# A change to a kernel

A Trainium2 kernel in raw Bass. Each change is traced through the code before it is run; then its result is given, and at the end why.

## The inputs

From the reference program:

~~~python
kernel_name = 'mk_early_fusion_d1_tok_img768_r4_1a9aac'
~~~

The reference program's inputs, by name, type and shape:

~~~text
x: float32 [2, 3, 64, 64]
txt: float32 [2, 128, 192]
L0_tok_W0: float32 [64, 48]
L0_tok_b0: float32 [64]
L0_tok_W1: float32 [64, 192]
L0_tok_b1: float32 [64]
L0_tok_W2: float32 [64, 768]
L0_tok_b2: float32 [64]
L0_tok_Wf: float32 [192, 192]
L0_tok_bf: float32 [192]
L0_tok_idx0: int32 [4096]
L0_tok_idx1: int32 [1024]
L0_tok_idx2: int32 [256]
L0_attn_w_qkv: float32 [192, 576]
L0_attn_b_qkv: float32 [576]
L0_attn_w_out: float32 [192, 192]
L0_attn_b_out: float32 [192]
L0_ffn_w_router: float32 [4, 192]
L0_ffn_gamma1: float32 [192]
L0_ffn_beta1: float32 [192]
L0_ffn_w1: float32 [1344, 192]
L0_ffn_b1: float32 [1344]
L0_ffn_w2: float32 [384, 960]
L0_ffn_b2: float32 [384]
~~~

## The kernel

This version passes the check below. Parts that the changes do not touch are left out, as marked.

~~~python
from contextlib import ExitStack
import numpy as np
import concourse.bass as bass
from concourse import mybir
F32 = mybir.dt.float32
F32R = mybir.dt.float32r
BF16 = mybir.dt.bfloat16
U32 = mybir.dt.uint32
ALU = mybir.AluOpType
ACT = mybir.ActivationFunctionType
AX_X = mybir.AxisListType.X
P = 128
B = 2
IMG = 64
CH = 3
GP = 16
EMBED = 64
D = 192
D2 = D - P
IMG_TOK = 256
TXT_TOK = 128
SEQ = IMG_TOK + TXT_TOK
TOK = B * SEQ
NT = TOK // P
TB = SEQ // P
# ... lines 26 to 29 left out
HEADS = B * H
GROUP = 4
GROUPS = HEADS // GROUP
STEPS = HEADS // 2
AHEAD = 4
LAST = STEPS + 1
PROBS = 8
VS = 32
# ... lines 38 to 62 stand in the diff
CAP = SEQ // 2
ORDER = (2, 5, 0, 3, 1, 4)
BLOCKS = [0, 24, 48, 96, 192]
KC = MT + 2
SMALL = 512 + E * P + D + 1
FIRST = (("eye", P), ("qkv_a", 3 * D), ("qkv_b", 3 * D))
LATER = (("interp1", 512), ("pick", 16), ("small", SMALL), ("w1", 2 * EMBED), ("w2", 8 * EMBED), ("w0", B * 96), ("tok_bias", 3),
         ("wf", 3 * D), ("b0", P))
EXPERTS = (("wout_a", D), ("wout_b", D), ("wr_a", E), ("wr_b", E), ("gb_a", 2), ("gb_b", 2), ("fc1_a", MLP), ("fc1_b", MLP))
# ... lines 72 to 104 left out
def ring_uses():
    uses = []
    for slot in range(-AHEAD * TB, END):
        step, i = divmod(slot, TB)
        if step + AHEAD < STEPS:
            uses.append(("S", step + AHEAD, i))
        if maxima_due(step, i) is not None:
            uses.append(("M", maxima_due(step, i)))
        if output_due(step, i) is not None:
            uses.append(("O", output_due(step, i)))
    return uses
def group_due(slot, first):
    g, rest = divmod(slot - first, 2 * TB)
    return g if rest == 0 and 0 <= g < GROUPS - 1 else None
def maxima_due(step, i):
    slot = step * TB + i + 2 * (AHEAD - 2)
    return slot // (2 * TB) if slot % (2 * TB) == 0 and 0 <= slot < GROUPS * 2 * TB else None
def values_due(step, i):
    slot = step * TB + i
# ... lines 124 to 127 left out
    return (GROUPS - 1, kt) if 0 <= kt < TB else None
def copy_due(step, i):
    slot = step * TB + i
    return GROUPS - 1 if slot == STEPS * TB + 2 else group_due(slot, 2 * TB + 4)
def output_due(step, i):
    slot = step * TB + i
    return GROUPS - 1 if slot == STEPS * TB + 2 else group_due(slot, 4 * TB)
def norm_due(step, i):
    slot = step * TB + i
    return GROUPS - 1 if slot == STEPS * TB + 2 else group_due(slot, 4 * TB + 1)
def turn_order():
    order = [("in", t) for t in range(NT)]
    for b in range(B):
        order += [("A0", b), ("X", b), ("Y", b)]
    return order + [("A1", b) for b in range(B)]
def early_fusion(nc, rows0, rows1, rows2, index, txt, first, later, experts, halves, second, out):
# ... lines 144 to 150 stand in the diff
            return ctx.enter_context(nc.sbuf_tensor(name, shape, dt))
        def sem(name):
            return ctx.enter_context(nc.semaphore(name))
        psum = ctx.enter_context(nc.psum_tensor("psum", [P, 8, 512], F32))
        first_sb = sb("first_sb", [P, width(FIRST)])
# ... lines 156 to 181 left out
        wqkv_b = of_first("qkv_b", D2 + 1)
        wout_a = of_experts("wout_a")
        wout_b = of_experts("wout_b", D2 + 1)
        wr_a = of_experts("wr_a")
        wr_b = of_experts("wr_b", D2)
        gb_a = of_experts("gb_a")
        gb_b = of_experts("gb_b", D2)
        fc1_a = of_experts("fc1_a")
        fc1_b = of_experts("fc1_b", D2 + 1)
        fc2_sb = sb("fc2_sb", [P, KC, D])
        gelu = sb("gelu", [P, MT, TOK])
# ... lines 193 to 204 left out
        fc2_b = gelu[:, 4:MT, :].rearrange("p c n -> p (c n)").rearrange("p (c d) -> p c d", c=KC)
        hid = sb("hid", [P, NT, D])
        xn = sb("xn", [P, NT, D])
# ... lines 208 to 214 left out
        x_a = sb("x_a", [P, TOK])
        x_b = sb("x_b", [D2 + 1, TOK])
# ... lines 217 to 227 left out
        att_a = sb("att_a", [P, TOK])
        att_b = sb("att_b", [D2 + 1, TOK])
        y0 = att
        xf_a, xf_b = att_a, att_b
# ... lines 232 to 246 left out
        weight_d = xn
        acc = hid
        mlp = y0
        gate_all = gelu[:, 0:E, :].rearrange("p c (b n) -> p b c n", b=B)
        z = y0
# ... lines 252 to 259 left out
        got0 = [sem(f"got0_{part}") for part in range(2)]
# ... lines 261 to 266 left out
        image_copied = sem("image_copied")
        v_done = sem("v_done")
        v_copied = sem("v_copied")
# ... lines 270 to 281 left out
        turned = sem("turned")
# ... lines 283 to 286 left out
        stack_ready = sem("stack_ready")
# ... lines 288 to 292 left out
        rows_in = [[sem(f"rows_in_{n}_{layer}") for n in range(GROUPS)] for layer in range(2)]
# ... lines 294 to 300 left out
        hid_ready = sem("hid_ready")
# ... lines 302 to 308 left out
        gate_all_ready = sem("gate_all_ready")
# ... lines 310 to 316 left out
        gelu_ready = sem("gelu_ready")
        weight_ready = sem("weight_ready")
        mlp_done = sem("mlp_done")
        mlp_copied = sem("mlp_copied")
# ... lines 321 to 324 left out
        stored = sem("stored")
        block = ctx.enter_context(nc.Block())
        def tile_count(layer, pair, i, a):
            return (layer * STEPS + pair) * 2 * TB + 2 * i + a + 1
        def slot_count(layer, pair, i):
            return (layer * STEPS + pair) * TB + i + 1
        def v_bank(layer, t):
            if layer == 0 and t == NT - 1:
                return 7
            return 2 + layer * (t % 2)
        def qk_bank(layer, t):
            return 4 if layer == 0 and t == NT - 1 else t % 2
        @block.sync
        def _(sp):
            sp.dma_start(ix[:], index).then_inc(in_idx, 16)
            sp.dma_start(hid[:, TB - 1:NT:TB, :], txt.rearrange("p (b d) -> p b d", b=B)).then_inc(in_txt, 16)
            sp.dma_start(first_sb[:], first).then_inc(in_qkv, 16)
            sp.dma_start(later_sb[:], later).then_inc(in_tok, 16)
            sp.wait_ge(got0[0], GP * 16)
# ... lines 344 to 348 left out
            for layer in range(2):
                for g in range(GROUPS):
                    sp.wait_ge(rows_ready, layer * GROUPS + g + 1)
# ... lines 352 to 363 left out
        def _(pool):
            pool.memset(x_b[D2:D2 + 1, :], 1.0).then_inc(ones_ready, 1)
            pool.wait_ge(ones_ready, 1)
            pool.memset(att_b[D2:D2 + 1, :], 1.0).then_inc(ones_ready, 1)
# ... lines 368 to 383 left out
            for j in range(32):
                gather(gat0[:, j, :], rows0, ix0[:, j:j + 1], got0[j // GP])
# ... lines 386 to 389 left out
            for t in range(NT):
                pool.wait_ge(mlp_copied, t + 1)
# ... lines 392 to 395 left out
        def _(pe):
            mm = nc.tensor.matmul
            def fold_pixels():
                pe.wait_ge(in_tok, 16)
                pe.wait_ge(turned, 2)
# ... lines 401 to 426 left out
            def image_base(gt):
                if gt:
                    pe.wait_ge(image_copied, gt)
                mm(psum[:, 3, 0:B * D], b0_sb[:], wf_sb[:, 0:1, :].to_broadcast([EMBED + 1, B, D]), start=True, stop=False)
                for b in range(B):
                    tok = slice((2 * b + gt) * P, (2 * b + gt + 1) * P)
                    at = psum[:, 3, b * D:(b + 1) * D]
# ... lines 434 to 442 stand in the diff
                pe.wait_ge(ev_level, 5 + gt)
                mm(psum[:, 3, 0:B * D], turned0[:, gt, :], w0f[:], start=False, stop=True).then_inc(image_done, 1)
            def turn(src, t, bank, done):
                nc.tensor.transpose(psum[:, bank, 0:P], src[:, t, 0:P], eye)
                nc.tensor.transpose(psum[0:D2, bank, P:2 * P], src[:, t, P:D], eye).then_inc(done, 1)
            def stack_copied(n, u):
                if u == 1:
                    pe.wait_ge(stack_ready_v, n + 1)
                else:
                    pe.wait_ge(stack_ready, 2 * n + (u > 0) + 1)
            def stack(layer, t, u):
                if layer * NT + t >= 1:
                    stack_copied(layer * NT + t - 1, u)
                if layer == 0 and t == NT - 1 and u == 2:
                    pe.wait_ge(v_copied, NT)
                for i in range(4):
                    c = 4 * u + i
                    nat = (nat_q, nat_k)[c // PAIRS]
                    pair = c % PAIRS
                    last = nc.tensor.transpose(
                        psum[:, 5 + u, i * P:(i + 1) * P],
                        nat[:, t % 2, 2 * pair:2 * pair + 2, :], eye)
                last.then_inc(stack_psum, 1)
# ... lines 466 to 470 left out
            def turn_input(t):
                pe.wait_ge(xn_ready, t + 1)
                if t >= 1:
                    pe.wait_ge(turned, t)
                if t >= 4:
                    pe.wait_ge(ev_level, 6)
                turn(xn, ORDER[t], 4, pe_turn)
            def project_tile(layer, t):
                n = layer * NT + t
                if layer == 0:
                    pe.wait_ge(turned, t + 1)
                else:
# ... lines 483 to 493 stand in the diff
                mm(psum[:, bank, 0:D], x_b[:, tok], wqkv_b[:, 2 * D:3 * D], start=False, stop=True).then_inc(v_done, 1)
                if t >= 2:
                    pe.wait_ge(high_ready, 2 * (n - 1))
                    pe.wait_ge(low_ready, n - 1)
                mm(psum[:, qk_bank(layer, t), 0:2 * D], x_a[:, tok], wqkv_a[:, 0:2 * D], start=True, stop=False)
                mm(psum[:, qk_bank(layer, t), 0:2 * D], x_b[:, tok], wqkv_b[:, 0:2 * D], start=False, stop=True).then_inc(qkv_done, 1)
            def project_text():
                turn_input(0)
                turn_input(1)
                project_tile(0, 0)
                project_tile(0, 1)
                fold_pixels()
            def project_images():
                turn_input(2)
                turn_input(3)
                project_tile(0, 2)
                project_tile(0, 3)
                image_base(1)
                stacks(0, 2)
# ... lines 513 to 524 stand in the diff
                    project_tile(1, t)
                    stacks(1, t - 1)
                stacks(1, NT - 1)
            def keep_clock(bank):
                mm(psum[:, bank, 0:256], eye, later_sb[:, 0:256], start=True, stop=True)
            def feed_forward_down(t, chunks):
# ... lines 531 to 538 stand in the diff
                if chunks[-1] == MT - 1:
                    last.then_inc(mlp_done, 1)
            def turn_lump(src, b, banks):
                for p in range(TB):
                    t = b * TB + p
                    nc.tensor.transpose(psum[:, banks[0], p * P:(p + 1) * P], src[:, t, 0:P], eye)
                    last = nc.tensor.transpose(psum[0:D2, banks[1], p * P:(p + 1) * P], src[:, t, P:D], eye)
# ... lines 546 to 555 stand in the diff
                    t = b * TB + p
                    tok = slice(t * P, (t + 1) * P)
                    at = psum[:, LOGIT_BANK[b], p * E:(p + 1) * E]
                    mm(at, xf_a[:, tok], wr_a[:], start=True, stop=False)
                    last = mm(at, xf_b[0:D2, tok], wr_b[:], start=False, stop=True)
# ... lines 561 to 568 left out
            def spread_gate(b, e):
                pe.wait_ge(gate_rows_ready, b + 1)
                n = b * E + e
                if e >= 2:
                    pe.wait_ge(gate_all_ready, n - 1)
                mm(psum[:, SPREAD_BANKS[b][e % 2], 0:SEQ], spread[:, e, :], gate_rows[:, TB * b:TB * (b + 1), :],
                   start=True, stop=True).then_inc(spread_done, 1)
            def count(b, n):
                pe.wait_ge(beats_ready, b * E * TB + n + 1)
                e = n // TB
                mm(psum[0:E, COUNT_BANK[b], 0:SEQ], pick_col[:, 7 - e:7 - e + E], beats[:, n % 4, :],
# ... lines 580 to 590 stand in the diff
                              start=True, stop=True)
                last.then_inc(chosen_psum, 1)
            def feed_forward_up(b, f):
                n = b * MT + f
                pe.wait_ge(hin_ready, b + 1)
                if n >= 2:
                    pe.wait_ge(gelu_ready, n - 1)
                if n == MT:
                    pe.wait_ge(weight_ready, 1)
                tok = slice(b * SEQ, (b + 1) * SEQ)
                mm(psum[:, 4 + n % 2, 0:SEQ], fc1_a[:, f * P:(f + 1) * P], x_a[:, tok], start=True, stop=False)
                mm(psum[:, 4 + n % 2, 0:SEQ], fc1_b[:, f * P:(f + 1) * P], x_b[:, tok],
                   start=False, stop=True).then_inc(fc1_done, 1)
            def attention(layer):
                def free_ring_bank(use):
# ... lines 606 to 608 left out
                    if layer == 0 and use[0] == "O" and use[1] >= GROUPS - 2:
                        pe.wait_ge(turned, turn_at["Y", 0] + 1)
# ... lines 611 to 613 left out
                    elif before[0] == "O":
                        pe.wait_ge(norm_ready, layer * GROUPS + before[1] + 1)
                    else:
                        pe.wait_ge(rows_ready, layer * GROUPS + before[1] + 1)
                def scores_for_max(pair, qt):
                    b, p = divmod(pair, PAIRS)
                    free_ring_bank(("S", pair, qt))
                    for a in range(2):
                        rows = slice(SLOT * a, SLOT * a + 3 * HD)
                        mm(psum[:, bank_of["S", pair, qt] + a, 0:SEQ],
                           q_t[rows, p, b * SEQ + qt * P:b * SEQ + (qt + 1) * P],
                           k_t[rows, p, b * SEQ:(b + 1) * SEQ], start=True, stop=True).then_inc(s1_done, 1)
                def turn_maxima(g):
                    free_ring_bank(("M", g))
                    pe.wait_ge(max_ready, slot_count(layer, 2 * g + 1, TB - 1))
                    for qt in range(TB):
                        last = nc.tensor.transpose(psum[0:GROUP, bank_of["M", g], qt * P:(qt + 1) * P],
                                                   neg_max[:, g % 3, qt, :], eye)
                    last.then_inc(rows_psum, 1)
                def scores_for_exp(pair, kt):
# ... lines 634 to 636 left out
                    for a in range(2):
# ... lines 638 to 641 left out
                        if layer == 1 and pair == kt == a == 0:
                            pe.wait_ge(gelu_ready, B * MT)
                            pe.wait_ge(mlp_copied, NT)
                        mm(psum[:, 4 + n % SCORES, 0:SEQ], k_t[rows, p, b * SEQ + kt * P:b * SEQ + (kt + 1) * P],
                           q_t[rows, p, b * SEQ:(b + 1) * SEQ], start=True, stop=True).then_inc(s2_done, 1)
                def weigh_values(g, kt):
                    b, h0 = divmod(g * GROUP, H)
                    if kt == 0 and g >= 1:
                        pe.wait_ge(out_t_ready, layer * GROUPS + g)
# ... lines 651 to 656 left out
                def turn_output(g):
                    free_ring_bank(("O", g))
                    pe.wait_ge(out_t_ready, layer * GROUPS + g + 1)
                    for qt in range(TB):
                        last = nc.tensor.transpose(psum[:, bank_of["O", g], qt * P:(qt + 1) * P],
                                                   out_t[:, g % 2, qt * P:(qt + 1) * P], eye)
                    last.then_inc(out_done, 1)
                def turn_attention(b):
                    pe.wait_ge(norm_ready, layer * GROUPS + (b + 1) * GROUPS // B)
# ... lines 666 to 669 left out
                    turn_lump(att, b, TURN_BANKS[b])
                def project_output(b, lump):
                    w_a, w_b, done = ((wout_a[:], wout_b[:], proj_done),
                                      (fc2_sb[:, MT, :], fc2_sb[0:D2 + 1, MT + 1, :], fc2_done))[layer]
                    pe.wait_ge(turned, turn_at[f"A{layer}", b] + 1)
                    first, end = LUMPS[lump]
                    for p in range(first, end):
                        tok = slice((b * TB + p) * P, (b * TB + p + 1) * P)
                        at = psum[:, TURN_BANKS[b][lump], (p - first) * D:(p - first + 1) * D]
                        mm(at, att_a[:, tok], w_a, start=True, stop=False)
                        last = mm(at, att_b[:, tok], w_b, start=False, stop=True)
                    last.then_inc(done, 1)
                if layer == 1:
                    feed_forward_up(1, 0)
                tiles = NT * (layer + 1) - (layer == 0)
                pe.wait_ge(stack_ready, 2 * tiles)
                pe.wait_ge(stack_ready_v, tiles)
                for slot in range(-AHEAD * TB, END):
                    step, i = divmod(slot, TB)
                    ahead = slot + AHEAD * TB
                    if 0 <= step < STEPS:
                        scores_for_exp(step, i)
                    if step + AHEAD < STEPS:
                        scores_for_max(step + AHEAD, i)
                    if maxima_due(step, i) is not None:
# ... lines 695 to 702 stand in the diff
                    if layer == 0 and LATE_SLOT <= ahead < LATE_SLOT + 3:
                        stack(0, NT - 1, ahead - LATE_SLOT)
                    if layer == 0 and ahead == FILL_SLOT:
                        pe.wait_ge(stack_ready, 2 * NT)
                        pe.wait_ge(stack_ready_v, NT)
                    if step == 0 or layer == 0 and FILL_SLOT <= ahead < AHEAD * TB:
                        keep_clock(7)
                    if layer == 1 and 1 <= ahead < MT:
                        feed_forward_up(1, ahead)
                    if layer == 1 and MT <= ahead < AHEAD * TB:
                        t, part_of = divmod(ahead - MT, 2)
                        feed_forward_down(TB + t, range(part_of * MT // 2, (part_of + 1) * MT // 2))
# ... lines 715 to 728 left out
                    if layer == 0 and slot == Y_SLOT:
                        pe.wait_ge(norm_ready, GROUPS - 2)
                        pe.wait_ge(rows_ready, GROUPS)
                        turn_expert(0)
                    if layer == 0 and slot == ROUTE_SLOT:
                        logits(0)
                turn_attention(1)
# ... lines 736 to 742 stand in the diff
            pe.wait_ge(in_qkv, 16)
            pe.wait_ge(ones_ready, 2)
            project_text()
            coarse_levels()
            image_base(0)
            turn_image(0)
            image_pixels(0)
            stacks(0, 0)
            stacks(0, 1)
# ... lines 752 to 782 stand in the diff
            attention(1)
        @block.scalar
        def _(act):
            def copy_folded():
                act.wait_ge(folded, 1)
                act.activation(w0f[:], psum[0:96, 4, 0:B * D].rearrange("p (b d) -> p b d", b=B), ACT.Copy)
            def coarse_levels():
                act.wait_ge(pe_tok, 1)
                act.activation(turned2[:], psum[0:96, 1, 0:B * P].rearrange("p (b j g) -> p j b g", b=B, j=8),
                               ACT.Copy).then_inc(ev_level, 1)
                act.wait_ge(pe_tok, 2)
                act.activation(level1_t[:], psum[0:EMBED, 2, 0:P], ACT.Identity, bias=tok_bias_sb[:, 1:2]).then_inc(ev_level, 1)
                act.activation(level2_t[:], psum[0:EMBED, 4, 0:32], ACT.Identity, bias=tok_bias_sb[:, 2:3]).then_inc(ev_level, 1)
                act.wait_ge(pe_tok, 3)
                act.activation(level2[:], psum[0:32, 1, 0:D], ACT.Copy).then_inc(ev_level, 1)
# ... lines 798 to 800 left out
            def turned_image(gt):
                act.wait_ge(image_turned, gt + 1)
                act.activation(turned0[:, gt, :], psum[0:96, 4, 0:P], ACT.Copy).then_inc(ev_level, 1)
            def copy_turned(kind, t, bank, dst_a, dst_b):
                tile = ORDER[t] if kind == "in" else t
                tok = slice(tile * P, (tile + 1) * P)
                act.wait_ge(pe_turn, turn_at[kind, t] + 1)
# ... lines 808 to 822 stand in the diff
                g = gate[:, b * TB:(b + 1) * TB]
                act.activation(g, g, ACT.Exp).then_inc(exp4_ready, 1)
            def copy_gate_rows(b):
                act.wait_ge(parts_psum, b + 1)
                act.activation(gate_rows[:, b * TB:(b + 1) * TB],
                               psum[0:3 * E, ROW_BANK[b], 0:TB * P // 2].bitcast(BF16).rearrange("p (t b) -> p t b", b=P),
                               ACT.Copy).then_inc(gate_rows_ready, 1)
            def copy_gate_all(b, e):
                act.wait_ge(spread_done, b * E + e + 1)
                act.activation(gate_all[:, b, e, :], psum[:, SPREAD_BANKS[b][e % 2], 0:SEQ], ACT.Copy).then_inc(gate_all_ready, 1)
            def gelus(b, f):
                n = b * MT + f
                act.wait_ge(fc1_done, n + 1)
                act.activation(gelu[:, f, b * SEQ:(b + 1) * SEQ], psum[:, 4 + n % 2, 0:SEQ], ACT.Gelu).then_inc(gelu_ready, 1)
            def copy_stack(layer, t, u):
# ... lines 838 to 840 left out
                act.activation((q_t if u == 0 else k_t)[:, pair:pair + 4, tile * P:(tile + 1) * P],
                               psum[:, 5 + u, :].rearrange("p (a b) -> p a b", b=P), ACT.Copy).then_inc(stack_ready, 1)
            def copy_middle_stack(t):
                tile = ORDER[t]
                act.wait_ge(stack_psum, 3 * t + 2)
                for dst, pair, i in ((q_t, 4, 0), (k_t, 0, 2)):
                    last = act.activation(dst[:, pair:pair + 2, tile * P:(tile + 1) * P],
                                          psum[:, 6, i * P:(i + 2) * P].rearrange("p (a b) -> p a b", b=P), ACT.Copy)
# ... lines 849 to 852 left out
            def high_parts(layer, t):
                n = layer * NT + t
                act.wait_ge(qkv_done, n + 1)
                if n == 0:
                    act.wait_ge(consts_ready, 1)
                if n >= 2:
                    act.wait_ge(stack_psum, 3 * (n - 1))
                src = psum[:, qk_bank(layer, t), 0:2 * D].rearrange("p (s h d) -> p s h d", s=2, h=H)
                for s, nat, slots in ((0, nat_q, (0, 2)), (1, nat_k, (0, 1))):
                    dst = nat[:, t % 2].bitcast(F32R)
                    for slot in slots:
                        last = act.activation(dst[:, :, slot * HD:(slot + 1) * HD], src[:, s], ACT.Copy)
                    last.then_inc(high_ready, 1)
            def copy_input(t):
                copy_turned("in", t, 4, x_a, x_b)
            def project_text():
                copy_input(0)
                copy_input(1)
                high_parts(0, 0)
                high_parts(0, 1)
                copy_folded()
            def project_images():
                copy_input(2)
                copy_input(3)
                high_parts(0, 2)
                high_parts(0, 3)
                stacks(0, 2)
                turned_image(1)
                stacks(0, 3)
# ... lines 882 to 893 stand in the diff
                    stacks(1, t - 1)
                stacks(1, NT - 1)
            def attention(layer):
                if layer == 1:
                    gelus(1, 0)
                for slot in range(-AHEAD * TB, END):
                    step, i = divmod(slot, TB)
                    ahead = slot + AHEAD * TB
                    if 0 <= step < STEPS:
                        for a in range(2):
                            n = tile_count(layer, step, i, a) - 1
                            head = 2 * step + a
                            act.wait_ge(s2_done, n + 1)
                            if layer * HEADS + head >= PROBS and i == 0:
# ... lines 908 to 915 stand in the diff
                        copy_stack(0, NT - 1, 2)
                    if maxima_due(step, i) is not None:
                        g = maxima_due(step, i)
                        act.wait_ge(rows_psum, layer * GROUPS + g + 1)
                        if g >= 2:
                            act.wait_ge(rows_in[layer][g - 2], 16 * GROUP // 2)
                        elif layer:
                            act.wait_ge(rows_in[0][GROUPS - 2 + g], 16 * GROUP // 2)
                        act.activation(max_row[:, g % 2, :], psum[0:GROUP, bank_of["M", g], 0:SEQ],
                                       ACT.Copy).then_inc(rows_ready, 1)
                    if layer == 1 and 1 <= ahead < MT:
                        gelus(1, ahead)
                    if layer == 1 and MT <= ahead < AHEAD * TB and (ahead - MT) % 2:
                        copy_down(TB + (ahead - MT) // 2)
                    if copy_due(step, i) is not None:
                        g = copy_due(step, i)
                        act.wait_ge(av_done, layer * GROUPS + g + 1)
                        act.activation(out_t[:, g % 2, :], psum[0:GROUP * VS, 7, 0:SEQ], ACT.Copy).then_inc(out_t_ready, 1)
                    if slot == TURN_SLOT:
                        copy_lump(f"A{layer}", 0)
                    if layer == 0 and slot == X_SLOT:
                        copy_lump("X", 0)
                    if layer == 0 and slot == Y_SLOT:
                        copy_expert_input(0)
                    if layer == 0 and slot == ROUTE_SLOT:
# ... lines 941 to 949 left out
            turned_image(0)
            spread_of_image()
            stacks(0, 0)
            stacks(0, 1)
            project_images()
# ... lines 955 to 975 stand in the diff
            attention(1)
        @block.vector
        def _(dve):
            chain = [0]
            def link(instruction):
# ... lines 981 to 988 left out
            def image_norm(gt):
                tiles = range(gt, NT, TB)
                dve.wait_ge(image_done, gt + 1)
                for b in range(B):
                    last = dve.bn_stats(stats[:, TB * b + gt, :], psum[:, 3, b * D:(b + 1) * D])
                link(last)
                settle(tiles)
                dve.tensor_copy(hid[:, gt:NT:TB, :], psum[:, 3, 0:B * D].rearrange("p (b d) -> p b d", b=B)).then_inc(image_copied, 1)
                dve.wait_ge(image_copied, gt + 1)
                if gt == 0:
                    middle_stack(0, 0)
                    root_of_image()
                normalised(gt, hid, xn, xn_ready, tiles)
# ... lines 1002 to 1027 left out
            def of_lump(b, lump):
                first, end = LUMPS[lump]
                return (slice(b * TB + first, b * TB + end),
                        psum[:, TURN_BANKS[b][lump], 0:(end - first) * D].rearrange("p (t d) -> p t d", d=D))
            def add_residual(b, lump):
                tiles, projected = of_lump(b, lump)
                dve.wait_ge(proj_done, 2 * b + lump + 1)
                dve.tensor_tensor(hid[:, tiles, :], projected, hid[:, tiles, :], ALU.add).then_inc(hid_ready, 1)
            def moments_of_sum(b):
                dve.wait_ge(hid_ready, 2 * (b + 1))
                moments(hid, range(b * TB, (b + 1) * TB), 2)
            def both_norms(b):
                tiles = range(b * TB, (b + 1) * TB)
                normalised(2 + b, hid, xn, xn_ready, tiles)
                normalised(2 + b, hid, y0, y_ready, tiles, 1)
            def add_normalised(b):
                tiles = slice(b * TB, (b + 1) * TB)
                dve.wait_ge(y_ready, (b + 1) * TB)
                dve.tensor_tensor(acc[:, tiles], hid[:, tiles], xn[:, tiles], ALU.add).then_inc(sum_ready, 1)
# ... lines 1047 to 1051 left out
            def middle_stack(layer, t):
                tile = ORDER[t] if layer == 0 else t
                n = 3 * (layer * NT + t) + 1
                dve.wait_ge(stack_psum, n + 1)
                for dst, pair, i in ((q_t, 4, 0), (k_t, 0, 2)):
                    last = dve.tensor_copy(dst[:, pair:pair + 2, tile * P:(tile + 1) * P],
                                           psum[:, 6, i * P:(i + 2) * P].rearrange("p (a b) -> p a b", b=P))
                last.then_inc(stack_ready_v, 1)
            def low_parts(layer, t):
                n = layer * NT + t
                dve.wait_ge(v_done, n + 1)
                v = psum[:, v_bank(layer, t), 0:D].rearrange("p (h d) -> p h d", d=HD)
                dve.tensor_copy(v_sb[:, ORDER[t] if layer == 0 else t, :, 0:HD], v).then_inc(v_copied, 1)
                dve.wait_ge(high_ready, 2 * (n + 1))
                bank = psum[:, qk_bank(layer, t), 0:2 * D].rearrange("p (s h d) -> p s h d", s=2, h=H)
                dve.tensor_tensor(nat_q[:, t % 2, :, HD:2 * HD].bitcast(F32R), bank[:, 0], nat_q[:, t % 2, :, 0:HD], ALU.subtract)
                dve.tensor_tensor(nat_k[:, t % 2, :, 2 * HD:3 * HD].bitcast(F32R), bank[:, 1], nat_k[:, t % 2, :, 0:HD],
                                  ALU.subtract).then_inc(low_ready, 1)
            def project(layer, first, end):
                for t in range(first, end):
                    low_parts(layer, t)
                    if t > first:
                        middle_stack(layer, t - 1)
                middle_stack(layer, end - 1)
# ... lines 1076 to 1092 left out
            def attention(layer):
                def normalise(g):
                    b, h0 = divmod(g * GROUP, H)
                    dve.wait_ge(out_done, layer * GROUPS + g + 1)
                    if layer == 1 and g == 0:
                        dve.wait_ge(mlp_added, NT)
                    o = psum[:, bank_of["O", g], 0:TB * P].rearrange("p (q h d) -> p q h d", q=TB, h=GROUP)
# ... lines 1100 to 1104 left out
                for slot in range(-AHEAD * TB, END):
                    step, i = divmod(slot, TB)
                    pair = step + AHEAD
                    if pair < STEPS:
                        g, half_of = divmod(pair, 2)
                        dve.wait_ge(s1_done, tile_count(layer, pair, i, 1))
                        if half_of == i == 0 and g >= 3:
                            dve.wait_ge(rows_psum, layer * GROUPS + g - 2)
                        bank = bank_of["S", pair, i]
# ... lines 1114 to 1121 stand in the diff
                        normalise(norm_due(step, i))
                    if layer == 0 and slot == TURN_SLOT:
                        add_halves()
                    if slot == PROJECT_SLOT:
                        for lump in range(2):
# ... lines 1127 to 1136 left out
            normalised(0, hid, xn, xn_ready, range(2, NT, TB))
# ... lines 1138 to 1140 left out
            low_parts(0, 0)
            low_parts(0, 1)
# ... lines 1143 to 1150 left out
            dve.tensor_copy(eye_bf[:], eye)
            dve.tensor_copy(pick_col[:], of_later("pick")[:, 0:15])
            dve.tensor_copy(masks[:], small_sb[0:E, 512 + E * P:SMALL])
            link(dve.tensor_copy(spread[:], small_sb[0:3 * E, 512:512 + E * P].rearrange("p (e n) -> p e n", e=E)))
            image_norm(0)
# ... lines 1156 to 1162 stand in the diff
                dve.wait_ge(gate_all_ready, b * E + e + 1)
                if n >= 4:
                    dve.wait_ge(counted, b * E * TB + n - 3)
                dve.tensor_scalar(beats[:, n % 4, :], gate_all[:, b, e, :], gate[:, TB * b + mt, e:e + 1], None,
                                  ALU.is_lt).then_inc(beats_ready, 1)
            def last_place(b):
                dve.wait_ge(counted, (b + 1) * E * TB)
                rank = psum[0:E, COUNT_BANK[b], 0:SEQ]
                link(dve.tensor_scalar(inside[:], rank, float(CAP), None, ALU.is_lt))
                link(dve.tensor_tensor(place[:], rank, inside[:], ALU.mult))
                link(dve.tensor_reduce(last_rank[:], place[:], AX_X, ALU.max))
                link(dve.tensor_scalar(room[:], last_rank[:], -1.0, float(CAP), ALU.mult, ALU.add))
            def choose(b):
                rank = psum[0:E, COUNT_BANK[b], 0:SEQ]
                link(dve.tensor_scalar(at_edge[:], rank, last_rank[:, 0:1], None, ALU.is_equal))
                link(dve.tensor_tensor_scan(place[:], ones_row[:], at_edge[:], 0.0, ALU.mult, ALU.add))
                link(dve.tensor_tensor(place[:], place[:], at_edge[:], ALU.mult))
                dve.scalar_tensor_tensor(chosen[:, b, :], place[:], room[:, 0:1], inside[:], ALU.is_le, ALU.mult)\
                   .then_inc(chosen_ready, 1)
            def expert_input(b):
                tok = slice(b * SEQ, (b + 1) * SEQ)
                dve.wait_ge(turned, turn_at["Y", b] + 1)
                dve.wait_ge(coef_psum, b + 1)
                dve.tensor_tensor(x_a[:, tok], x_a[:, tok], psum[:, COEF_BANKS[b][0], 0:SEQ], ALU.mult)
                dve.tensor_tensor(x_b[:, tok], x_b[:, tok], psum[0:D2 + 1, COEF_BANKS[b][1], 0:SEQ], ALU.mult).then_inc(hin_ready, 1)
# ... lines 1188 to 1199 left out
            def project_experts():
                low_parts(1, 0)
                low_parts(1, 1)
                add_normalised(1)
                middle_stack(1, 0)
                output_weights()
                for t in range(2, NT):
                    low_parts(1, t)
                    middle_stack(1, t - 1)
# ... lines 1209 to 1221 stand in the diff
            last_place(1)
            choose(1)
            expert_input(1)
            project_experts()
            attention(1)
            for lump in range(2):
                form_output(1, lump)
def kernel(x, txt, L0_tok_W0, L0_tok_b0, L0_tok_W1, L0_tok_b1, L0_tok_W2, L0_tok_b2, L0_tok_Wf, L0_tok_bf,
# ... lines 1230 to 1243 left out
    w0 = np.zeros((EMBED, B, GP, B, CH), np.float32)
    for b in range(B):
        w0[:, b, :, b, :] = a["L0_tok_W0"].reshape(EMBED, GP, CH)
# ... lines 1247 to 1250 left out
    bias = lambda w, b: np.concatenate([w, b[None, :]], axis=0)
# ... lines 1252 to 1257 left out
    wqkv = bias(a["L0_attn_w_qkv"], a["L0_attn_b_qkv"])
    wout = bias(a["L0_attn_w_out"], a["L0_attn_b_out"])
    wr = a["L0_ffn_w_router"].T
    gb = np.stack([a["L0_ffn_gamma1"], a["L0_ffn_beta1"]], axis=1)
    fc1 = bias(a["L0_ffn_w1"].T, a["L0_ffn_b1"])
    fc2 = np.zeros((KC * P, 2 * D), np.float32)
    fc2[:MLP + D + 1] = bias(a["L0_ffn_w2"].T, a["L0_ffn_b2"])
    arrays = {
        "rows0": patches(1), "rows1": patches(2), "rows2": patches(4),
        "index": np.concatenate([index("L0_tok_idx1", (64, 2, 8), (1, 0, 2)).reshape(P, 8),
                                 index("L0_tok_idx2", (16, 8, 2), (1, 0, 2)).reshape(P, 2),
                                 index("L0_tok_idx0", (2, P, GP), (1, 0, 2)).reshape(P, 32)], axis=1),
# ... lines 1270 to 1279 left out
        "experts": pack(EXPERTS, {"wout_a": wout[:P], "wout_b": wout[P:], "wr_a": wr[:P], "wr_b": wr[P:],
                                  "gb_a": gb[:P], "gb_b": gb[P:], "fc1_a": fc1[:P, :MLP], "fc1_b": fc1[P:, :MLP]}),
# ... lines 1282 to 1286 left out
    args = [nc.dram_tensor(k, v.shape, mybir.dt.from_np(v.dtype), kind="ExternalInput").ap() for k, v in arrays.items()]
    out = nc.dram_tensor("out", (B, SEQ, D), F32, kind="ExternalOutput").ap()
# ... lines 1289 to 1291 left out
~~~

## The check

Each version is built for the chip and then run in the instruction-level simulator with its race detector on. The run must end, and the outputs must be finite and agree with the reference within bounds. A version can fail by a data race, a semaphore race, a deadlock, NaN or inf, wrong values, a read of memory that it has not written, or a refusal by the build. The simulator fills memory that was never written with NaN and refuses most reads of bytes that still belong to an earlier tile.

## Change 1, to the kernel above

~~~diff
--- before.py
+++ after.py
@@ -38,25 +38,26 @@
 UNITS = 2
 SCORES = 3
 END = STEPS * TB + 3
-LATE_SLOT = 3
-FILL_SLOT = 7
+LATE_SLOT = 1
+FILL_SLOT = 5
 TURN_SLOT = 26
 PROJECT_SLOT = 27
 NORM_SLOT = 31
 X_SLOT = 32
-Y_SLOT = 33
-ROUTE_SLOT = 34
+Y_SLOT = 34
+ROUTE_SLOT = 33
 ROW_SLOT = 36
 LUMPS = ((0, 2), (2, 3))
 TURN_BANKS = ((1, 3), (4, 5))
-Y_BANKS = (0, 2)
+ROUTER_BANKS = ((1, 3), (2, 6))
+Y_BANKS = ((0, 2), (0, 3))
 LOGIT_BANK = (1, 7)
 ROW_BANK = (3, 7)
 SPREAD_BANKS = ((1, 3), (6, 7))
-COUNT_BANK = (6, 1)
-COEF_BANKS = ((1, 3), (4, 5))
+COUNT_BANK = (6, 4)
+COEF_BANKS = ((1, 3), (5, 7))
 PICK_BANK = 4
-DOWN_BANK = (6, 7, 3, 7, 6, 7)
+DOWN_BANK = (6, 7, 6, 7, 6, 7)
 MLP = 4 * D
 MT = MLP // P
 E = 4
@@ -144,7 +145,7 @@
     uses = ring_uses()
     bank_of = {u: 2 * (n % UNITS) for n, u in enumerate(uses)}
     use_at = {u: n for n, u in enumerate(uses)}
-    assert {bank_of["O", g] for g in range(GROUPS - 2, GROUPS)} == set(Y_BANKS)
+    assert {bank_of["O", g] for g in range(GROUPS - 2, GROUPS)} == set(Y_BANKS[0])
     turn_at = {u: n for n, u in enumerate(turn_order())}
     with ExitStack() as ctx:
         def sb(name, shape, dt=F32):
@@ -434,9 +435,11 @@
                     mm(at, interp1[:, tok], level1[:], start=False, stop=False)
                     mm(at, interp2[:, tok], level2[:], start=False, stop=False)
             def turn_image(gt):
-                pe.wait_ge(got0[gt], GP * 16)
                 if gt:
                     pe.wait_ge(turned, 2 + 2 * gt)
+                    for n in range(8):
+                        keep_clock(4)
+                pe.wait_ge(got0[gt], GP * 16)
                 nc.tensor.transpose(psum[0:96, 4, 0:P], gat0[:, GP * gt:GP * (gt + 1), :].rearrange("p j c -> p (j c)"),
                                     eye).then_inc(image_turned, 1)
             def image_pixels(gt):
@@ -483,11 +486,9 @@
                     pe.wait_ge(hin_ready, t // TB + 1)
                     if t == 0:
                         pe.wait_ge(turned, turn_at["Y", 1] + 1)
-                    if t == 1:
-                        pe.wait_ge(mlp_copied, TB)
                 tile = ORDER[t] if layer == 0 else t
                 tok = slice(tile * P, (tile + 1) * P)
-                if n >= 1:
+                if n >= 1 and n != NT - 1:
                     pe.wait_ge(v_copied, n - layer)
                 bank = v_bank(layer, t)
                 mm(psum[:, bank, 0:D], x_a[:, tok], wqkv_a[:, 2 * D:3 * D], start=True, stop=False)
@@ -513,12 +514,14 @@
                 turn_image(1)
                 stacks(0, 3)
                 image_pixels(1)
+                for n in range(5):
+                    keep_clock(4)
                 turn_input(4)
                 turn_input(5)
                 project_tile(0, 4)
+                project_tile(0, 5)
                 stacks(0, 4)
             def project_experts():
-                project_tile(1, 1)
                 turn_chosen()
                 stacks(1, 0)
                 for t in range(2, NT):
@@ -531,8 +534,8 @@
                 pe.wait_ge(gelu_ready, (t // TB + 1) * MT)
                 if t == 0:
                     pe.wait_ge(gate_all_ready, B * E)
-                if t == NT - 1:
-                    pe.wait_ge(mlp_copied, TB + 1)
+                if t in (TB - 1, NT - 1):
+                    pe.wait_ge(mlp_copied, t - 1)
                 for c in chunks:
                     last = mm(psum[:, DOWN_BANK[t], 0:D], gelu[:, c, t * P:(t + 1) * P], fc2_sb[:, c, :],
                               start=c == 0, stop=c == MT - 1)
@@ -546,10 +549,10 @@
                 last.then_inc(pe_turn, 1)
             def turn_router(b):
                 pe.wait_ge(xn_ready, NT + (b + 1) * TB)
-                turn_lump(xn, b, TURN_BANKS[b])
+                turn_lump(xn, b, ROUTER_BANKS[b])
             def turn_expert(b):
                 pe.wait_ge(y_ready, (b + 1) * TB)
-                turn_lump(y0, b, Y_BANKS)
+                turn_lump(y0, b, Y_BANKS[b])
             def logits(b):
                 pe.wait_ge(turned, turn_at["X", b] + 1)
                 for p in range(TB):
@@ -580,11 +583,14 @@
                    start=n == 0, stop=n == E * TB - 1).then_inc(counted, 1)
             def coefficients(b):
                 pe.wait_ge(chosen_ready, b + 1)
+                if b == 1:
+                    pe.wait_ge(mlp_copied, 2)
                 mm(psum[:, COEF_BANKS[b][0], 0:SEQ], masks[:, 0:P], chosen[:, b, :], start=True, stop=True)
                 mm(psum[0:D2 + 1, COEF_BANKS[b][1], 0:SEQ], masks[:, P:D + 1], chosen[:, b, :],
                    start=True, stop=True).then_inc(coef_psum, 1)
             def turn_chosen():
                 pe.wait_ge(hin_ready, B)
+                pe.wait_ge(mlp_copied, TB)
                 for t in range(NT):
                     b, p = divmod(t, TB)
                     last = mm(psum[:, PICK_BANK, t * E:(t + 1) * E], chosen[:, b, p * P:(p + 1) * P], eye_bf[0:E, 0:E],
@@ -695,8 +701,6 @@
                         turn_maxima(maxima_due(step, i))
                     if output_due(step, i) is not None:
                         turn_output(output_due(step, i))
-                    if layer == 0 and ahead == 0:
-                        project_tile(0, NT - 1)
                     if layer == 0 and ahead == LATE_SLOT:
                         pe.wait_ge(high_ready, 2 * NT)
                         pe.wait_ge(low_ready, NT)
@@ -736,7 +740,7 @@
                 if layer == 0:
                     spread_gate(0, 2)
                     spread_gate(0, 3)
-                    for n in range(TB):
+                    for n in range(E * TB):
                         count(0, n)
                 for lump in range(2):
                     project_output(1, lump)
@@ -752,31 +756,32 @@
             project_images()
             pe.wait_ge(in_out, 16)
             attention(0)
-            for n in range(TB, E * TB):
-                count(0, n)
+            pe.wait_ge(gate_all_ready, E)
+            for n in range(6):
+                keep_clock(1)
+            coefficients(0)
+            for f in range(3):
+                if f == 0:
+                    pe.wait_ge(hid_ready, 2 * B)
+                feed_forward_up(0, f)
             turn_router(1)
             turn_expert(1)
+            feed_forward_up(0, 3)
             logits(1)
-            pe.wait_ge(gate_all_ready, E)
-            for n in range(4):
-                keep_clock(1)
-            coefficients(0)
-            feed_forward_up(0, 0)
-            feed_forward_up(0, 1)
+            feed_forward_up(0, 4)
             pe.wait_ge(in_qkv, 32)
             project_tile(1, 0)
             gates_to_rows(1)
-            feed_forward_up(0, 2)
+            feed_forward_up(0, 5)
             spread_gate(1, 0)
             spread_gate(1, 1)
-            feed_forward_up(0, 3)
+            project_tile(1, 1)
             spread_gate(1, 2)
             spread_gate(1, 3)
-            for f in range(4, MT):
-                feed_forward_up(0, f)
-                for n in range(2 * TB):
-                    count(1, 2 * TB * (f - 4) + n)
+            pe.wait_ge(gelu_ready, MT - 1)
             for t in range(TB):
+                for n in range(E):
+                    count(1, t * E + n)
                 feed_forward_down(t, range(MT))
             coefficients(1)
             project_experts()
@@ -808,15 +813,16 @@
                 act.activation(dst_a[:, tok], psum[:, bank, 0:P], ACT.Copy)
                 act.activation(dst_b[0:D2, tok], psum[0:D2, bank, P:2 * P], ACT.Copy).then_inc(turned, 1)
             def copy_lump(kind, b):
+                banks = (ROUTER_BANKS if kind == "X" else TURN_BANKS)[b]
                 tok = slice(b * SEQ, (b + 1) * SEQ)
                 act.wait_ge(pe_turn, turn_at[kind, b] + 1)
-                act.activation(att_a[:, tok], psum[:, TURN_BANKS[b][0], 0:SEQ], ACT.Copy)
-                act.activation(att_b[0:D2, tok], psum[0:D2, TURN_BANKS[b][1], 0:SEQ], ACT.Copy).then_inc(turned, 1)
+                act.activation(att_a[:, tok], psum[:, banks[0], 0:SEQ], ACT.Copy)
+                act.activation(att_b[0:D2, tok], psum[0:D2, banks[1], 0:SEQ], ACT.Copy).then_inc(turned, 1)
             def copy_expert_input(b):
                 tok = slice(b * SEQ, (b + 1) * SEQ)
                 act.wait_ge(pe_turn, turn_at["Y", b] + 1)
-                act.activation(x_a[:, tok], psum[:, Y_BANKS[0], 0:SEQ], ACT.Identity, scale=gb_a[:, 0:1], bias=gb_a[:, 1:2])
-                act.activation(x_b[0:D2, tok], psum[0:D2, Y_BANKS[1], 0:SEQ], ACT.Identity,
+                act.activation(x_a[:, tok], psum[:, Y_BANKS[b][0], 0:SEQ], ACT.Identity, scale=gb_a[:, 0:1], bias=gb_a[:, 1:2])
+                act.activation(x_b[0:D2, tok], psum[0:D2, Y_BANKS[b][1], 0:SEQ], ACT.Identity,
                                scale=gb_b[:, 0:1], bias=gb_b[:, 1:2]).then_inc(turned, 1)
             def exp_logits(b):
                 act.wait_ge(logits_in, b + 1)
@@ -882,12 +888,12 @@
                 copy_input(4)
                 copy_input(5)
                 high_parts(0, 4)
+                high_parts(0, 5)
                 stacks(0, 4)
             def copy_down(t):
                 act.wait_ge(mlp_done, t + 1)
                 act.activation(mlp[:, t, :], psum[:, DOWN_BANK[t], 0:D], ACT.Copy).then_inc(mlp_copied, 1)
             def project_experts():
-                high_parts(1, 1)
                 stacks(1, 0)
                 for t in range(2, NT):
                     high_parts(1, t)
@@ -908,8 +914,6 @@
                                 act.wait_ge(av_done, (layer * HEADS + head - PROBS) // GROUP + 1)
                             act.activation(prob[:, head % PROBS, i, :], psum[:, 4 + n % SCORES, 0:SEQ], ACT.Exp,
                                            scale=float(HD) ** -0.5).then_inc(exp_ready, 1)
-                    if layer == 0 and ahead == 0:
-                        high_parts(0, NT - 1)
                     if layer == 0 and ahead == LATE_SLOT + 2:
                         copy_stack(0, NT - 1, 0)
                         copy_middle_stack(NT - 1)
@@ -955,21 +959,21 @@
             attention(0)
             copy_gate_all(0, 2)
             copy_gate_all(0, 3)
+            for f in range(3):
+                gelus(0, f)
             copy_lump("X", 1)
             copy_expert_input(1)
+            gelus(0, 3)
             exp_logits(1)
-            gelus(0, 0)
-            gelus(0, 1)
+            gelus(0, 4)
             high_parts(1, 0)
             copy_gate_rows(1)
-            gelus(0, 2)
             copy_gate_all(1, 0)
             copy_gate_all(1, 1)
-            gelus(0, 3)
+            gelus(0, 5)
+            high_parts(1, 1)
             copy_gate_all(1, 2)
             copy_gate_all(1, 3)
-            for f in range(4, MT):
-                gelus(0, f)
             for t in range(TB):
                 copy_down(t)
             project_experts()
@@ -1114,8 +1118,6 @@
                         dve.tensor_reduce(neg_max[:, g % 3, i, 2 * half_of:2 * half_of + 2],
                                           psum[:, bank:bank + 2, 0:SEQ],
                                           AX_X, ALU.max, negate=True).then_inc(max_ready, 1)
-                    if layer == 0 and slot == 1 - AHEAD * TB:
-                        low_parts(0, NT - 1)
                     if layer == 0 and slot == ROUTE_SLOT:
                         softmax(0)
                     if norm_due(step, i) is not None:
@@ -1156,7 +1158,9 @@
             middle_stack(0, 1)
             project(0, 2, 4)
             image_norm(1)
-            project(0, 4, NT - 1)
+            low_parts(0, 4)
+            low_parts(0, 5)
+            middle_stack(0, 4)
             attention(0)
             def compare(b, n):
                 e, mt = divmod(n, TB)
@@ -1209,13 +1213,13 @@
                 middle_stack(1, NT - 1)
             for n in range(E * TB):
                 compare(0, n)
+            last_place(0)
+            choose(0)
             for lump in range(2):
                 add_residual(1, lump)
+            expert_input(0)
             moments_of_sum(1)
-            last_place(0)
             both_norms(1)
-            choose(0)
-            expert_input(0)
             softmax(1)
             for n in range(E * TB):
                 compare(1, n)
~~~

### Trace

1. The hunks in order.
- Constants: LATE_SLOT 3→1, FILL_SLOT 7→5, Y and ROUTE slots swapped (34, 33). New ROUTER_BANKS, Y_BANKS per batch, COUNT_BANK[1] 1→4, COEF_BANKS[1] (4,5)→(5,7), DOWN_BANK[2] 3→6.
- The assert takes Y_BANKS[0].
- `turn_image`: `keep_clock(4)` fillers, bank 4.
- `project_tile`: the `mlp_copied` wait leaves, and tile n = 5 skips its `v_copied` wait.
- `project_images` (PE): fillers; `project_tile(0, 5)` now stands before `stacks(0, 4)`. `project_experts` loses tile (1,1).
- `feed_forward_down`: `mlp_copied` waits for t = 2 and 5.
- `turn_router`, `turn_expert`, `coefficients`, `turn_chosen`: banks, and two waits on `mlp_copied`.
- PE attention: the late tile-5 projection leaves; all 12 `count(0, n)` move into the tail.
- PE main line between the attentions: reordered.
- Scalar: copy banks; `high_parts(0, 5)` and `high_parts(1, 1)` moved; gelus reordered.
- Vector: `low_parts(0, 5)` moved before `middle_stack(0, 4)`; `choose(0)` and `expert_input(0)` moved.

2. Sizes. MLP = 768, so MT = 6; TB = 3, NT = 6, E = 4. Twelve stacked transposes per tile give PAIRS = 6, hence H = 12, GROUPS = 6, STEPS = 12, END = 39.

3. Slots 33 and 34. Does logits before Y form a cycle? X is turned at 32 and copied by the scalar queue at 32. PE does logits at 33, vector does `softmax(0)` at 33, and scalar exponentiates at 33. Y is turned at 34 and copied after that. The order of `turned` stays A0, X, Y. O uses fall at slots 12, 18, 24, 30, 36 and 38, so banks 0 and 2 are taken by Y between O3 (normalised at 31, `norm_ready` 4 awaited) and O4, whose `free_ring_bank` waits for `turn_at["Y", 0] + 1`. No cycle.

4. ROUTER_BANKS[1] = (2, 6). Is bank 6 still the rank of batch 0? `choose(0)` reads it, and the vector queue reaches `both_norms(1)`, which raises `xn_ready`, after that. `turn_router(1)` waits for `xn_ready` of that batch. Y_BANKS[1] = (0, 3): bank 3 holds coefficients read by `expert_input(0)`, which also precedes `both_norms(1)`. Closed.

5. COUNT_BANK[1] = 4. Up-chunks alternate between banks 4 and 5: n = 4 uses 4, n = 5 uses 5. `pe.wait_ge(gelu_ready, MT - 1)` is 5, so the gelu of n = 4 has read bank 4. Down tiles use 6, 7, 6; t = 0 waits for `gate_all_ready` 8, and t = 2 waits for `mlp_copied` 1. `coefficients(1)` uses 5 and 7: gelu 6 is awaited by the down tile, and `mlp_copied` 2 frees bank 7. PICK_BANK 4 is written after `hin_ready` 2, which follows the reads of `choose(1)`. These all close.

6. `project_tile(1, 1)` uses v bank 3 and qk bank 1. Bank 3 was Y(1)'s second bank, copied before `turned` reached Y(1), which tile (1,0) awaited. Bank 1 held coefficients, finished by `hin_ready` 1. The scalar `high_parts(1, 1)` has n = 7 and waits for `stack_psum` 18, met by the stacks of layer 0. Closed.

7. The early projection of tile 5. `v_bank(0, 5)`: "if layer == 0 and t == NT - 1: return 7". `qk_bank(0, 5)` is 4. Is bank 7 free when V is written? Stack (0,3) unit 2 used `5 + u` = 7, and its scalar copy precedes `copy_input(5)` on that strict FIFO queue; `project_tile` awaits `turned` 6. Bank 4 held turned input 5 and is released by the same count. The write itself is in order.

8. What comes next in bank 7? The PE queue now reads `project_tile(0, 4)`, `project_tile(0, 5)`, `stacks(0, 4)`. `stack(0, 4, 2)` transposes into `psum[:, 5 + u, i * P:(i + 1) * P]`, that is bank 7, columns 0 to 511. V of tile 5 sits in bank 7, columns 0 to 191, until `low_parts(0, 5)` executes `dve.tensor_copy(v_sb[...], v).then_inc(v_copied, 1)`.

9. Which wait holds `stack(0, 4, 2)` until `v_copied` is 6? The printed guard is "if layer == 0 and t == NT - 1 and u == 2: pe.wait_ge(v_copied, NT)". For t = 4 it is false. `stack_copied(3, 2)` asks for `stack_ready` 2*3 + 1 + 1 = 8, raised by the scalar copies of tile 3, which come before any work on tile 5. Tile 5's skipped `v_copied` wait covers nothing here either.

10. The body of `stacks` is left out (lines 466 to 470). Its late counterpart waits for `high_ready` 2*NT and `low_ready` NT before tile 5; the matching need for tile 4 is `high_ready` 10 and `low_ready` 5. `low_ready` 5 comes from `low_parts(0, 4)`, before the vector queue begins the V copy of tile 5. The data of tile 4 gives no reason for waiting on tile 5.

11. Was it ordered before the change? `stacks(0, 4)` came first, attention waited for `stack_ready` 2*5 = 10, and only then did tile 5 write bank 7. Its own stack then waited for `v_copied` 6. The move takes tile 5 in front of stack 4 while the guard still names tile 5 only.

12. Timing. After `low_ready` 5, PE issues eight transposes into banks 5 and 6 and then four into bank 7, while the vector engine does its copy from bank 7. The Trainium skill's PSUM page says that a TensorE write and a VectorE read of one bank and quadrant need a semaphore between them, and that a collision gives an error rather than a stall. Nothing printed orders the pair. If PE were first, V of tile 5 would also be replaced by transposes.

13. Is there a hang nearby? `high_parts(0, 5)` waits for `stack_psum` 3*4 = 12, reached by the stacks of tiles 0 to 3. `low_parts(0, 5)` waits for `high_ready` 12. `middle_stack(0, 4)` waits for `stack_psum` 14, which PE gives without waiting on vector's later work. No cycle, so the run reaches the bank 7 pair.

14. Weighing: slots, banks and waits of the later phases close. The unordered pair is the PE transpose of stack (0,4) unit 2 against the vector read of V tile 5 in bank 7, early in layer 0. The forecast is a data race found by the detector, with wrong values only as its consequence. The one reservation is the unprinted body of `stacks`.

Verdict before the run: it fails with a data race (chance of passing: 12 in 100).

### Result

The version failed with a data race.

~~~text
PsumBankConflict: PSUM bank conflict (core 0): PE WRITE(psum) and the earlier DVE READ(psum) both use PSUM bank 7, partitions 0-31, and nothing orders them: the earlier instruction is DVE instruction #66 and engine PE is only synchronized with DVE instructions through #65.
Prior Instruction I-2535 : DVE TensorCopy wait:S[v_done]>=6 out=[dt.float32@v_sb_set+1536:[[2304, 128], [32, 12], [1, 16]]] in=[dt.float32@psum_set+3584:[[4096, 128], [1, 192]]]  update:S[v_copied]++1
Current Instruction I-483 :  PE Matmult wait:S[stack_ready]>=8 out=[dt.float32@psum_set+3584:[[4096, 128], [1, 128]]] in=[dt.float32@first_sb_set:[[1280, 128], [1, 128]], dt.float32@nat_k_set+256:[[1536, 128], [1, 128]]] start_tensor_calc=True stop_tensor_calc=True is_transpose=True tile_size=(128, 128) tile_position=(0, 0) 
~~~

## Trying a fix

Steps 8 and 9 found it: PE I-483, `stack(0, 4, 2)`, waits only `stack_ready>=8` and overwrites bank 7 under DVE #66, the V copy after `v_done>=6`. The repair can hold that stack until `v_copied` reaches 6; widening its existing guard to tile 4 does so.

~~~diff
--- before.py
+++ after.py
@@ -457,5 +457,5 @@
                 if layer * NT + t >= 1:
                     stack_copied(layer * NT + t - 1, u)
-                if layer == 0 and t == NT - 1 and u == 2:
+                if layer == 0 and t >= NT - 2 and u == 2:
                     pe.wait_ge(v_copied, NT)
                 for i in range(4):
~~~

`v_copied` 6 is raised by the very copy that must finish first. It needs `v_done` 6, already issued by PE, and `low_parts(0, 4)`, whose `high_ready` 10 needs only `stack_psum` 9. None waits for stack 4, so no cycle appears. The later banks printed for the tail also close. The remaining risk is a second fault in the reordered phases or in left-out lines that the early stop hid. Chance of passing: 82 in 100.

The patched version passed the check.

The run confirms that waiting for `v_copied` 6 closes the pair and builds no cycle; the patched version was not run on a chip. It is a cure, keeps the whole change, and gives up the overlap of stack 4's last unit with the V copy. Moving `project_tile(0, 5)` behind the stack would undo a line. The forecast's "needs only `stack_psum` 9" is false: `high_parts(0, 4)` also waits for `qkv_done` 5.

## Why change 1 failed

The deciding rule is in the PSUM page of the Trainium skill: two engines in one bank and quadrant need ordering. Before the change, queue order protected the read, since tile 5 was projected only after the stacks of tile 4 had been copied out. By that page a chip raises `PSUM_COLLISION` and colliding reads mostly return wrong data, so a chip would be exposed to that fault if the two overlap (not run).

The trace in hindsight. The forecast of the trace was right. Steps 7 to 9 decided it, and they hold. Step 1 is wrong in one detail that decides nothing: only nine of the twelve `count(0, n)` move, since the first three already stood in the tail of attention.

Step 10 rested on the left-out body of `stacks`. The message settles that doubt: the last DVE instruction that PE knows of is likely the `low_ready` increment of tile 4. Step 3 also leaned on unprinted lines for the slot where X is turned. The bank and slot choices examined in steps 3 to 6 remain in the patched version, which passed.

To carry over. When a projection is moved ahead of another tile's stacks, list every later access to its PSUM bank in the new queue order. Check that each is ordered, by a wait of its own or through a chain of earlier waits, after the accesses of other engines to the same bank and quadrant, since a guard written for one tile number does not follow the move.
